# A change to a kernel

A Trainium2 kernel in raw Bass. Each change is traced through the code before it is run; then its result is given, and at the end why.

## The inputs

From the reference program:

~~~python
kernel_name = 'mk_adj_resnorm_d2_adj_r2_4db42d'
_drawn_inputs = setup_inputs
def setup_inputs(seed: int=0):
    np.random.seed(seed)
    _w = jnp.asarray
    def _rec_inputs():
        import jax
        import jax.numpy as jnp
        _gk = jax.random.key(seed)
        x = -0.0002928 + 1 * jax.random.normal(jax.random.fold_in(_gk, 1), (4096, 256), jnp.float32)
        _w = (1.0 + jnp.arange(4096, dtype=jnp.float32)) ** (-0.5)
        _w = _w / _w.mean()
        _pij = jnp.clip(0.00195312 * _w[:, None] * _w[None, :], 0.0, 1.0)
        _a = jax.random.uniform(jax.random.fold_in(_gk, 2), (4096, 4096)) < _pij
        adj = _a.astype(jnp.int32)
        return (x, adj)
    x, adj = _rec_inputs()
    def _L0_gnn_setup():
        import jax, jax.numpy as jnp
        import numpy as np
        EPS = 1e-08
        key = jax.random.key(seed)
        k1, k2, k3 = jax.random.split(key, 3)
        N, IN_DIM, OUT_DIM = (4096, 256, 256)
        h = jax.random.normal(k1, (N, IN_DIM), dtype=jnp.float32)
        adj = jax.random.randint(k2, (N, N), 0, 2, dtype=jnp.int32)
        W = jax.random.normal(k3, (OUT_DIM, IN_DIM), dtype=jnp.float32) * (1.0 / np.sqrt(IN_DIM))
        return {'h': h, 'adj': adj, 'W': W}
    _L0_gnn_all = _L0_gnn_setup()
    _L0_gnn_in = {k: v for k, v in _L0_gnn_all.items() if k in ('W',)}
    del _L0_gnn_all
    def _L1_gnn_setup():
        import jax, jax.numpy as jnp
        import numpy as np
        N, D_IN, D_OUT = (4096, 256, 256)
        key = jax.random.key(seed)
        ks = jax.random.split(key, 8)
        scale_in = 1.0 / np.sqrt(D_IN)
        scale_cat = 1.0 / np.sqrt(2 * D_OUT)
        return {'x': jax.random.normal(ks[0], (N, D_IN), dtype=jnp.float32), 'adj': jax.random.randint(ks[1], (N, N), 0, 2, dtype=jnp.int32), 'W_self': jax.random.uniform(ks[2], (D_IN, D_OUT), jnp.float32, -scale_in, scale_in), 'b_self': jax.random.uniform(ks[3], (D_OUT,), jnp.float32, -scale_in, scale_in), 'W_nb': jax.random.uniform(ks[4], (D_IN, D_OUT), jnp.float32, -scale_in, scale_in), 'b_nb': jax.random.uniform(ks[5], (D_OUT,), jnp.float32, -scale_in, scale_in), 'W_comb': jax.random.uniform(ks[6], (2 * D_OUT, D_OUT), jnp.float32, -scale_cat, scale_cat), 'b_comb': jax.random.uniform(ks[7], (D_OUT,), jnp.float32, -scale_cat, scale_cat)}
    _L1_gnn_all = _L1_gnn_setup()
    _L1_gnn_in = {k: v for k, v in _L1_gnn_all.items() if k in ('W_self', 'b_self', 'W_nb', 'b_nb', 'W_comb', 'b_comb')}
    del _L1_gnn_all
    return {'x': x, 'adj': adj, 'L0_gnn_W': _L0_gnn_in['W'], 'L1_gnn_W_self': _L1_gnn_in['W_self'], 'L1_gnn_b_self': _L1_gnn_in['b_self'], 'L1_gnn_W_nb': _L1_gnn_in['W_nb'], 'L1_gnn_b_nb': _L1_gnn_in['b_nb'], 'L1_gnn_W_comb': _L1_gnn_in['W_comb'], 'L1_gnn_b_comb': _L1_gnn_in['b_comb']}
def setup_inputs(seed=0):
    import zlib
    import numpy as np
    out = dict(_drawn_inputs(seed))
    spreads = {}
    factors = {'L1_gnn_b_self': 6.225, 'L1_gnn_b_nb': 5.271, 'L1_gnn_b_comb': 3.169}
    for name, (base, spread) in spreads.items():
        noise = np.random.default_rng([zlib.crc32(name.encode()), seed]).standard_normal(out[name].shape)
        drawn = base * np.exp(spread * noise) if base else spread * noise
        out[name] = jnp.asarray(drawn.astype(out[name].dtype))
    for name, factor in factors.items():
        out[name] = (out[name] * factor).astype(out[name].dtype)
    return out
~~~

## The kernel

This version passes the check below. Parts that the changes do not touch are left out, as marked.

~~~python
from contextlib import ExitStack
import concourse.bass as bass
from concourse import mybir
F32, F16, F8, I32, U8 = (mybir.dt.float32, mybir.dt.float16, mybir.dt.float8e4, mybir.dt.int32,
                          mybir.dt.uint8)
ALU = mybir.AluOpType
ACT = mybir.ActivationFunctionType
AX = mybir.AxisListType
P = 128
N, D = 4096, 256
KD = D // P
NB = N // P
GB = 4
G = NB // GB
GW = GB * P
NPAIR = G // 2
HW = GW // 2
STEP_TILES = 2 * GB
DIRECT = {0: 0, 1: 1, 4: 2, 5: 3}
TURNED = {2: (0, 0), 3: (0, 1), 6: (1, 0), 7: (1, 1)}
MGROUP0_STEP = 4
AHEAD = 3
AUG = D + 2
COS_EPS = 1e-8
LN_EPS = 1e-5
UNIT_SCALE = 4096.0
PROB_SCALE = 4096.0
FEAT_RANGE = 16384.0
NORM_SCALE = 2048.0
EPS_MATTERS_BELOW = 0.5
def wait(engine, semaphore, value):
    if not (isinstance(value, int) and value <= 0):
        engine.wait_ge(semaphore, value)
def wait_apart(engine, semaphore, value, passed):
    wait(engine, semaphore, value)
    if not isinstance(value, int):
        engine.sem_inc(passed, 1)
def tiles_before(a):
    pairs = sum(G - 1 - k for k in range(a))
    return GB * a + STEP_TILES * pairs, GB * (a + pairs), (GB * a + STEP_TILES * pairs) // 2
class Steps:
    def __init__(self, engine, semaphore, base):
        self.engine, self.semaphore, self.base, self.count = engine, semaphore, base, 0
    def step(self, instruction):
        instruction.then_inc(self.semaphore, 1)
        self.count += 1
        return self.base + self.count
    def join(self, value):
        self.engine.wait_ge(self.semaphore, value)
def gnn_program(nc, xT, x, adjT, w0T, w_selfT, b_self, w_nbT, b_nb, w_comb, b_comb, out):
    mask_spill = nc.dram_tensor("mask_spill", [G, P, NB, GW], U8, kind="Internal").ap()
    x1_spill = nc.dram_tensor("x1_spill", [G, P, GB, D], F32, kind="Internal").ap()
    norm_row_dram = nc.dram_tensor("norm_row_dram", [NB, P], F32, kind="Internal").ap()
    xT_v = xT.rearrange("(k p) i -> p k i", p=P)
    x_v = x.rearrange("(g q p) d -> g p q d", q=GB, p=P)
    out_v = out.rearrange("(b p) d -> b p d", p=P)
    adjT_v = adjT.rearrange("(c s p) i -> c p s i", s=GB, p=P)
    adj_diag_v = bass.AP(adjT.tensor, 0, [[N + 1, P], [P * (N + 1), NB]])
    ctx = ExitStack()
    with ctx:
        def sb(name, shape, dt):
            return ctx.enter_context(nc.sbuf_tensor(name, shape, dt))
        def sem(name):
            return ctx.enter_context(nc.semaphore(name))
        big = sb("big", [P, G, GB * (AUG + D) // 2], F32)
        big16 = big[:, :, :].bitcast(F16)
        def wh_of(g):
            return big[:, g, 0:GB * D].rearrange("p (b d) -> p b d", d=D)
        def partial_of(g):
            return big[:, g, 0:GB * (D + 1)].rearrange("p (b d) -> p b d", d=D + 1)
        def x1_hi_of(g):
            return big16[:, g, 0:GB * AUG].rearrange("p (b d) -> p b d", d=AUG)
        def x1_lo_of(g):
            return big16[:, g, GB * AUG:GB * (AUG + D)].rearrange("p (b d) -> p b d", d=D)
# ... lines 75 to 78 left out
        work = sb("work", [P, 8 * GW], F32)
# ... lines 80 to 88 left out
        setup_w = mgroup[:, 0, :].bitcast(F32)
        w_selfT_sb = setup_w[:, 0:KD * D].rearrange("p (k n) -> p k n", k=KD)
        w_nbT_sb = setup_w[:, KD * D:2 * KD * D].rearrange("p (k n) -> p k n", k=KD)
        w_comb_sb = setup_w[:, 2 * KD * D:4 * KD * D].rearrange("p (k n) -> p k n", k=2 * KD)
        norm_bc = mgroup[:, 1, :].bitcast(F32)
        w0T_sb = sb("w0T_sb", [P, KD, D], F32)
        mixw = sb("mixw", [P, 2 * KD, D], F32)
        bias_col = sb("bias_col", [P, 2 * KD], F32)
        agg_rows = sb("agg_rows", [P, 2 * D], F32)
        agg = agg_rows[:, :].rearrange("p (r d) -> p r d", r=2)
        bias_wide = agg_rows[:, :].rearrange("p (k m) -> p k m", k=2 * KD)
        bias_comb = sb("bias_comb", [1, D], F32)
        bias_bc = sb("bias_bc", [P, D], F32)
        ident = sb("ident", [P, P], F32)
        ident16 = sb("ident16", [P, P], F16)
        ones = sb("ones", [P, P], F32)
        xres = sb("xres", [P, GB, D], F32)
        rows = sb("rows", [P, GB, D], F32)
        summed = sb("summed", [P, GB, AUG], F32)
        trT = sb("trT", [P, 2, 2 * KD, P], F32)
        damp = trT[:, :, :, :].rearrange("p r k i -> p r (k i)")
        nsq = sb("nsq", [P, NB], F32)
        nsq_safe = sb("nsq_safe", [P, NB], F32)
        unit_mul = sb("unit_mul", [P, NB], F32)
        rnorm = sb("rnorm", [P, NB], F32)
        norm = sb("norm", [P, NB], F32)
        norm_row = sb("norm_row", [NB, P], F32)
# ... lines 116 to 136 left out
        ps = ctx.enter_context(nc.psum_tensor("ps", [P, 8, GW], F32))
        def wh_ps(slot, b):
            return ps[:, 2 * slot + b // 2, (b % 2) * D:(b % 2 + 1) * D]
        def unitT_ps(slot, half):
            return ps[:, 4 + 2 * half + slot, :].bitcast(F16).rearrange("p (k i) -> p k i", k=KD)
        def score_ps(tile):
            return ps[:, tile % 2, :]
        def turned_ps(u, width):
            return ps[:, 2 + u, 0:width]
        def attn_ps(q, width):
            return ps[:, 4 + q, 0:width]
        def agg_ps(q, width):
            return ps[:, (2 + q) % 4, 0:width]
        def tr_ps(slot):
            return ps[:, 6 + slot, :]
        def dense_ps(slot):
            return ps[:, 4 + slot, 0:D]
# ... lines 154 to 163 left out
        nsq_ready = sem("nsq_ready")
# ... lines 165 to 174 left out
        setup_copied = sem("setup_copied")
        extremes_ready = sem("extremes_ready")
        extremes_turned = sem("extremes_turned")
        norms_copied = sem("norms_copied")
        norm_row_stored = sem("norm_row_stored")
        norm_bc_loaded = sem("norm_bc_loaded")
        scale_row_ready = sem("scale_row_ready")
        scales_done = sem("scales_done")
        scales_ready = sem("scales_ready")
        flag_ready = sem("flag_ready")
        diag_arg_ready = sem("diag_arg_ready")
        diag_exp_ready = sem("diag_exp_ready")
        feat_ready = sem("feat_ready")
# ... lines 188 to 212 left out
        xb_loaded = [sem(f"xb_loaded{i}") for i in range(GB)]
        agg_done = sem("agg_done")
        rdeg_ready = sem("rdeg_ready")
        agg_ready = sem("agg_ready")
        tr_done = sem("tr_done")
        tr_ready = sem("tr_ready")
        dense_done = sem("dense_done")
        dense_read = sem("dense_read")
        y_ready = sem("y_ready")
        y_stored = [sem(f"y_stored{i}") for i in range(GB)]
        block = ctx.enter_context(nc.Block())
        PHASE0_POOL = G * 3
        @block.sync
        def _(sync):
            def load_xT(g):
                sync.dma_start(xT_sb[:, g % 4], xT_v[:, :, g * GW:(g + 1) * GW]).then_inc(xT_loaded[g % 4], 16)
            sync.dma_start(w0T_sb[:, :, :], w0T.rearrange("(k p) n -> p k n", p=P)).then_inc(w0_loaded, 16)
            for g in range(4):
                load_xT(g)
            def load_direct(a, b, m, slot):
                sync.dma_start(adj_sb[:, slot, :].rearrange("p (s i) -> p s i", s=2),
                               adjT_v[b, :, 2 * m:2 * m + 2, a * GW:(a + 1) * GW]).then_inc(adj_loaded[slot], 16)
            def load_turned(a, b, h, slot):
                sync.dma_start(adj_sb[:, slot, :].rearrange("p (s i) -> p s i", s=GB),
                               adjT_v[a, :, :, bass.ds(b * GW + h * HW, HW)]).then_inc(adj_loaded[slot], 16)
            def load_unit(a, b, m, slot):
                if m % 2 == 0:
                    load_direct(a, b, m // 2, slot)
                else:
                    load_turned(a, b, m // 2, slot)
            def store_direct(a, b, m, slot):
                sync.dma_start(mask_spill[a, :, bass.ds(b * GB + 2 * m, 2), :],
                               mask[:, slot, :].bitcast(U8).rearrange("p (s i) -> p s i", s=2)).then_inc(mask_stored[slot], 16)
            def store_turned(a, b, h, slot):
                sync.dma_start(mask_spill[b, :, a * GB:(a + 1) * GB, h * HW:(h + 1) * HW],
                               mask[:, slot, :].bitcast(U8).rearrange("p (s i) -> p s i", s=GB)).then_inc(mask_stored[slot], 16)
# ... lines 249 to 267 left out
            def diagonal(a):
                t0, _, u0 = tiles_before(a)
                for m in range(2):
                    slot = (u0 + m) % 4
                    if a + 1 < G:
                        sync.wait_ge(prob_ready, t0 + 2 * m + 2)
                        load_unit(a, a + 1, m + 2, slot)
                    sync.wait_ge(mask_ready, u0 + m + 1)
                    store_direct(a, a, m, slot)
            def pair(a, b, last):
                t0, u0 = tiles_before(a)[0] + GB, tiles_before(a)[2] + 2
                for m in range(4):
                    slot = (u0 + m) % 4
                    wait_apart(sync, prob_ready, (b - a - 1) * STEP_TILES + (t0 + 2 * m + 2), sync_passed)
                    if not last:
                        load_unit(a, b + 1, m, slot)
                    elif m < 2:
                        load_direct(a + 1, a + 1, m, slot)
                    elif a + 2 < G:
                        load_unit(a + 1, a + 2, m - 2, slot)
                    wait_apart(sync, mask_ready, (b - a - 1) * 4 + (u0 + m + 1), sync_passed)
                    if m % 2 == 0:
                        store_direct(a, b, m // 2, slot)
                    else:
                        store_turned(a, b, m // 2, slot)
            def load_mgroup(ig, slot):
                sync.dma_start(mgroup[:, slot, :].bitcast(U8), mask_spill[ig].rearrange("p b i -> p (b i)")).then_inc(mgroup_loaded[slot], 16)
# ... lines 295 to 318 left out
            def load_xb(ig, q):
                sync.dma_start(xres[:, q, :], x1_spill[ig, :, q, :]).then_inc(xb_loaded[q], 16)
            for q in range(GB):
                load_xb(0, q)
            def finish(ig, slot, last_pair):
                for q in range(GB):
                    wait_apart(sync, y_ready, ig * GB + q + 1, sync_passed)
                    sync.dma_start(out_v[ig * GB + q], rows[:, q, :]).then_inc(y_stored[q], 16)
                    if not (last_pair and slot == 1):
                        load_xb(ig + 1, q)
                if not last_pair:
                    load_mgroup(ig + 2, slot)
# ... lines 331 to 338 left out
        def _(pool):
            pool.memset(ident[:, :], 0.0).then_inc(consts_cleared, 1)
            pool.memset(ident16[:, :], 0.0).then_inc(consts_cleared, 1)
            pool.memset(ones[:, :], 1.0).then_inc(ones_ready, 1)
            pool.memset(tiny[:, :], 1e-36)
            pool.memset(unit_scale[:, :], UNIT_SCALE)
            pool.memset(ln_eps[:, :], LN_EPS)
            pool.memset(minus_half[:, :], -0.5).then_inc(ones_ready, 1)
            pool.wait_ge(consts_cleared, 2)
            for m in (ident, ident16):
                pool.affine_select(out=m[:, :], in_=m[:, :], compare_op=ALU.not_equal, fill=1.0, base=0,
                                   pattern=[[-1, P]], channel_multiplier=1).then_inc(consts_ready, 1)
            pool.wait_ge(ones_ready, 2)
            def norms(g):
                cols = slice(g * GB, (g + 1) * GB)
                pool.wait_ge(nsq_ready, g + 1)
                pool.tensor_tensor(nsq_safe[:, cols], nsq[:, cols], tiny[:, :], ALU.add).then_inc(pool_step, 1)
                pool.wait_ge(pool_step, g * 3 + 1)
                pool.tensor_tensor(rnorm[:, cols], nsq_safe[:, cols], minus_half[:, :], ALU.pow).then_inc(pool_step, 1)
                pool.wait_ge(pool_step, g * 3 + 2)
                pool.tensor_tensor(norm[:, cols], nsq[:, cols], rnorm[:, cols], ALU.mult).then_inc(pool_step, 1)
                pool.wait_ge(pool_step, g * 3 + 3)
                pool.tensor_tensor(unit_mul[:, cols], rnorm[:, cols], unit_scale[:, :], ALU.mult).then_inc(norm_ready, 1)
            for g in range(G):
                norms(g)
            def inv_std(b, q):
                pool.wait_ge(moments_ready, b + 1)
                pool.tensor_tensor(var_eps[:, q:q + 1], meanvar[:, q, 1:2], ln_eps[:, :], ALU.add).then_inc(pool_step, 1)
                pool.wait_ge(pool_step, PHASE0_POOL + 1 + b)
                pool.tensor_tensor(rstd[:, q:q + 1], var_eps[:, q:q + 1], minus_half[:, 0:1], ALU.pow).then_inc(rstd_ready, 1)
            with pool.Fori(0, 2 * G) as ig:
                for q in range(GB):
                    inv_std(ig * GB + q, q)
        @block.scalar
        def _(act):
            def squares(g):
                act.wait_ge(wh_copied, g + 1)
                wait(act, nsq_ready, g)
                for b in range(GB):
                    ins = act.activation(rows[:, b, :], wh_of(g)[:, b, :], ACT.Square,
                                         accum_out=nsq[:, g * GB + b:g * GB + b + 1])
                ins.then_inc(nsq_ready, 1)
            def unitT_out(g):
                act.wait_ge(unitT_done, g + 1)
                act.activation(unitT_hi[:, :, g * GW:(g + 1) * GW], unitT_ps(g % 2, 0), ACT.Copy).then_inc(unitT_hi_ready, 1)
            def unit_heads(g):
                act.wait_ge(norm_ready, g + 1)
                wait(act, unitT_done, g - 1)
                for b in range(GB):
                    ins = act.activation(unit[:, g % 2, 0, b, :], wh_of(g)[:, b, :], ACT.Copy,
                                         scale=unit_mul[:, g * GB + b:g * GB + b + 1])
                ins.then_inc(unit_hi_ready, 1)
            squares(0)
            squares(1)
            unit_heads(0)
            def setup_out(n, to, bank, width):
                act.wait_ge(setup_done, n + 1)
                act.activation(to, ps[:, bank, 0:width], ACT.Copy).then_inc(setup_copied, 1)
            for g in range(1, G):
                if g + 1 < G:
                    squares(g + 1)
                unit_heads(g)
                if g == G - 2:
                    setup_out(0, mixw[:, 0:KD, :].rearrange("p k n -> p (k n)"), 3, KD * D)
# ... lines 403 to 407 left out
            def exponentials(t, f, r, since):
                with act.If(eps_matters == 1):
                    wait_apart(act, score_damped, f + 1, act_passed)
                wait_apart(act, score_done, t + 1, act_passed)
                wait(act, prob_ready, t - since + 1)
                act.activation(expo[:, r, :], score_ps(r), ACT.Exp, scale=1.0 / (UNIT_SCALE * UNIT_SCALE)).then_inc(exp_ready, 1)
            def heads(t, s):
                act.wait_ge(prob_ready, t + 1)
                wait(act, attn_done, t - GB + 1)
                act.activation(prob_hi[:, s, :], prob[:, s, :], ACT.Copy, scale=PROB_SCALE).then_inc(prob_hi_ready, 1)
            def unit_mask(u_slot, s, stored):
                wait_apart(act, mask_stored[u_slot], stored, act_passed)
                act.activation(mask[:, u_slot, :], prob[:, s:s + 2, :].rearrange("p r i -> p (r i)"), ACT.Sign,
                               saturate=False).then_inc(mask_ready, 1)
            def diagonal(a):
                t0, f0, u0 = tiles_before(a)
                exponentials(t0, f0, 0, STEP_TILES)
                if a == 0:
                    unitT_out(G - 1)
                for j in range(GB):
                    if j + 1 < GB:
                        exponentials(t0 + j + 1, f0 + j + 1, j + 1, STEP_TILES if j == 0 else STEP_TILES - 2)
                    heads(t0 + j, j)
                    if j % 2:
                        u = u0 + j // 2
                        unit_mask(u % 4, j - 1, 16 * (u // 4))
            def pair(a, b):
                t0, f0, u0 = (first + more for first, more in zip(tiles_before(a), (GB, GB, 2)))
                n = b - a - 1
                tile = lambda j: n * STEP_TILES + (t0 + j)
                exponentials(tile(0), n * GB + f0, 0, GB)
                exponentials(tile(1), n * GB + (f0 + 1), 1, GB)
                for j in range(STEP_TILES):
                    if j == 2:
                        exponentials(tile(4), n * GB + (f0 + 2), 2, GB + 2)
                    heads(tile(j), j % GB)
                    if j == 3:
                        exponentials(tile(5), n * GB + (f0 + 3), 3, GB + 2)
                    if j % 2:
                        m = j // 2
                        unit_mask((u0 + m) % 4, (j - 1) % GB, n * 16 + 16 * ((u0 + m) // 4))
# ... lines 449 to 460 left out
            def mean_and_transposes(b, q):
                slot = q % 2
                act.wait_ge(agg_done, b + 1)
                act.wait_ge(rdeg_ready, b + 1)
                wait(act, tr_done, b - 1)
                act.activation(agg[:, slot, :], agg_ps(q, D), ACT.Copy, scale=rdeg[:, q:q + 1]).then_inc(agg_ready, 1)
                act.wait_ge(tr_done, b + 1)
                wait(act, dense_done, b - 1)
                act.activation(trT[:, slot].rearrange("p k i -> p (k i)"), tr_ps(slot), ACT.Copy).then_inc(tr_ready, 1)
            for q in range(GB):
                mean_and_transposes(q, q)
            with act.Fori(1, G) as ig:
                for q in range(GB):
                    mean_and_transposes(ig * GB + q, q)
        @block.vector
        def _(dve):
            def widen_biases():
                dve.wait_ge(setup_loaded, 16 * 6)
                dve.wait_ge(ones_ready, 2)
                for k in range(2 * KD):
                    ins = dve.tensor_scalar(bias_wide[:, k, :], ones[:, :], bias_col[:, k:k + 1], None, ALU.mult)
                ins.then_inc(bias_wide_ready, 1)
            def copy_wh(g):
                dve.wait_ge(wh_done, g + 1)
                dve.tensor_copy(wh_of(g).rearrange("p (a b) d -> p a (b d)", a=2),
                                ps[:, 2 * (g % 2):2 * (g % 2) + 2, :]).then_inc(wh_copied, 1)
            def unit_tails(g):
                dve.wait_ge(unit_hi_ready, g + 1)
                dve.wait_ge(wh_copied, g + 1)
                for b in range(GB):
                    ins = dve.scalar_tensor_tensor(out=unit[:, g % 2, 1, b, :], in0=wh_of(g)[:, b, :],
                                                   scalar=unit_mul[:, g * GB + b:g * GB + b + 1],
                                                   in1=unit[:, g % 2, 0, b, :], op0=ALU.mult, op1=ALU.subtract)
                ins.then_inc(unit_ready, 1)
            def unitT_out(g):
                dve.wait_ge(unitT_done, g + 1)
                dve.tensor_copy(unitT_lo[:, :, g * GW:(g + 1) * GW], unitT_ps(g % 2, 1)).then_inc(unitT_lo_ready, 1)
# ... lines 498 to 517 left out
            chain.join(chain.step(dve.tensor_reduce(scale_row[0:1, 3:4], ps[0:1, 2, P:2 * P], AX.X, ALU.min)))
            dve.tensor_scalar(eps_flag[0:1, :], scale_row[0:1, 3:4], EPS_MATTERS_BELOW, None, ALU.is_lt).then_inc(flag_ready, 1)
            dve.tensor_copy(norm_row[:, :], ps[0:NB, 2, 2 * P:3 * P]).then_inc(norms_copied, 1)
            dve.wait_ge(scales_done, 1)
# ... lines 522 to 524 left out
            def split_features(g):
                grp = bass.ds(g * GB, GB)
                dve.tensor_scalar(feat_hi[:, grp, 0:D], wh_of(g), scales[:, 0:1], None, ALU.mult).then_inc(feat_hi_step, 1)
                dve.wait_ge(feat_hi_step, g + 1)
                dve.scalar_tensor_tensor(out=feat_lo[:, grp, :], in0=wh_of(g), scalar=scales[:, 0:1],
                                         in1=feat_hi[:, grp, 0:D], op0=ALU.mult, op1=ALU.subtract).then_inc(feat_ready, 1)
            split_features(0)
            unitT_out(G - 2)
            dve.wait_ge(flag_ready, 1)
            eps_matters = dve.value_load(eps_flag[0:1, 0:1], min_val=0, max_val=1)
            def diagonal_weights():
                chain.join(chain.step(dve.tensor_scalar(diag_b[:, :], nsq[:, :], COS_EPS, None, ALU.add)))
                chain.join(chain.step(dve.reciprocal(diag_w[:, :], diag_b[:, :])))
                dve.tensor_tensor(diag_a[:, :], nsq[:, :], diag_w[:, :], ALU.mult).then_inc(diag_arg_ready, 1)
                dve.wait_ge(diag_loaded, 16)
                chain.join(chain.step(dve.tensor_scalar(diag_b[:, :], adj_diag[:, :], 0.0, -PROB_SCALE, ALU.is_gt, ALU.mult)))
                dve.wait_ge(diag_exp_ready, 1)
                chain.join(chain.step(dve.scalar_tensor_tensor(out=diag_w[:, :], in0=diag_b[:, :], scalar=PROB_SCALE,
                                                               in1=diag_e[:, :], op0=ALU.add, op1=ALU.mult)))
            def damping(a, jb, t, f, r):
                with dve.If(eps_matters == 1):
                    dve.wait_ge(norm_bc_loaded, 16)
                    dve.wait_ge(score_done, t + 1)
                    n_i = norm_bc[:, a * GW:(a + 1) * GW]
                    n_j = norm[:, bass.ds(jb, 1)]
                    dve.tensor_scalar(damp[:, 0, :], n_i, n_j, COS_EPS, ALU.mult, ALU.add).then_inc(damp_step, 1)
                    dve.wait_ge(damp_step, f * 3 + 1)
                    dve.reciprocal(damp[:, 1, :], damp[:, 0, :]).then_inc(damp_step, 1)
                    dve.wait_ge(damp_step, f * 3 + 2)
                    dve.scalar_tensor_tensor(out=damp[:, 0, :], in0=n_i, scalar=n_j, in1=damp[:, 1, :],
                                             op0=ALU.mult, op1=ALU.mult).then_inc(damp_step, 1)
                    dve.wait_ge(damp_step, f * 3 + 3)
                    dve.tensor_tensor(score_ps(r), score_ps(r), damp[:, 0, :], ALU.mult).then_inc(score_damped, 1)
            def mask_direct(t, f, r, s, u, u_slot, loaded):
                dve.wait_ge(exp_ready, f + 1)
                dve.wait_ge(adj_loaded[u_slot], loaded)
                wait(dve, prob_hi_ready, t - GB + 1)
                wait(dve, mask_ready, u - 1)
                dve.scalar_tensor_tensor(out=prob[:, s, :], in0=adj_sb[:, u_slot, (s % 2) * GW:(s % 2 + 1) * GW], scalar=0.0,
                                         in1=expo[:, r, :], op0=ALU.is_gt, op1=ALU.mult).then_inc(prob_ready, 1)
            def mask_turned(t, s, u, u_slot, loaded):
                dve.wait_ge(score_done, t + 1)
                dve.wait_ge(adj_loaded[u_slot], loaded)
                wait(dve, prob_hi_ready, t - GB + 1)
                wait(dve, mask_ready, u - 1)
                dve.scalar_tensor_tensor(out=prob[:, s, :], in0=adj_sb[:, u_slot, (s % 2) * GW:(s % 2 + 1) * GW], scalar=0.0,
                                         in1=score_ps(s), op0=ALU.is_gt, op1=ALU.mult).then_inc(prob_ready, 1)
            def tails(t, s):
                dve.wait_ge(prob_hi_ready, t + 1)
                dve.wait_ge(prob_ready, t + 1)
                dve.scalar_tensor_tensor(out=prob_lo[:, s, :], in0=prob[:, s, :], scalar=PROB_SCALE, in1=prob_hi[:, s, :],
                                         op0=ALU.mult, op1=ALU.subtract).then_inc(prob_lo_ready, 1)
# ... lines 577 to 585 left out
            def attention_out(a, t):
                dve.wait_ge(attn_done, t + 1)
                for q in range(GB):
                    dve.scalar_tensor_tensor(out=summed[:, q, 0:D + 1], in0=feat_hi[:, a * GB + q, 0:D + 1],
                                             scalar=diag_w[:, a * GB + q:a * GB + q + 1], in1=attn_ps(q, D + 1),
                                             op0=ALU.mult, op1=ALU.add).then_inc(attn_copied, 1)
            def softmax_scale(a):
                dve.wait_ge(attn_copied, (a + 1) * GB)
                if a:
                    chain.join(chain.step(dve.tensor_tensor(summed[:, :, 0:D + 1], summed[:, :, 0:D + 1], partial_of(a), ALU.add)))
                chain.join(chain.step(dve.reciprocal(rsum[:, :], summed[:, :, D])))
                chain.join(chain.step(dve.tensor_scalar(rsum_s[:, :], rsum[:, :], scales[:, 1:2], None, ALU.mult)))
            def residual(a, q):
                chain.join(chain.step(dve.scalar_tensor_tensor(
                    out=summed[:, q, 0:D], in0=feat_lo[:, a * GB + q, :], scalar=diag_w[:, a * GB + q:a * GB + q + 1],
                    in1=summed[:, q, 0:D], op0=ALU.mult, op1=ALU.add)))
                if q == 0:
                    dve.wait_ge(xres_loaded, (a + 1) * 16)
                dve.scalar_tensor_tensor(out=summed[:, q, 0:D], in0=summed[:, q, 0:D], scalar=rsum_s[:, q:q + 1],
                                         in1=xres[:, q, :], op0=ALU.mult, op1=ALU.add).then_inc(summed_ready, 1)
            def moments(a, q):
                dve.wait_ge(summed_ready, a * GB + q + 1)
                chain.join(chain.step(dve.bn_stats(stats[:, q, :], summed[:, q, 0:D])))
                dve.bn_aggr(meanvar[:, q, :], stats[:, q, :]).then_inc(moments_ready, 1)
            def normalised(a, q):
                dve.wait_ge(rstd_ready, a * GB + q + 1)
                if q == 0:
                    wait(dve, x1_stored, a * 16)
                    dve.memset(x1_hi_of(a)[:, :, D:D + 1], 1.0).then_inc(x1_ones_ready, 1)
                dve.tensor_scalar(rows[:, q, :], summed[:, q, 0:D], meanvar[:, q, 0:1],
                                  rstd[:, q:q + 1], ALU.subtract, ALU.mult).then_inc(rows_ready, 1)
            def split_x1(a, q):
                dve.wait_ge(rows_ready, a * GB + q + 1)
                chain.join(chain.step(dve.tensor_scalar(x1_hi_of(a)[:, q, 0:D], rows[:, q, :], NORM_SCALE, None, ALU.mult)))
                dve.scalar_tensor_tensor(out=x1_lo_of(a)[:, q, :], in0=rows[:, q, :], scalar=NORM_SCALE,
                                         in1=x1_hi_of(a)[:, q, 0:D], op0=ALU.mult, op1=ALU.subtract).then_inc(x1_ready, 1)
# ... lines 622 to 631 left out
            def diagonal(a, between):
                t0, f0, u0 = tiles_before(a)
                for j in range(GB):
                    u = u0 + j // 2
                    if j == GB - 1 and a:
                        turned_out(a - 1, G - 1, 1, t0 - 1)
                    damping(a, a * GB + j, t0 + j, f0 + j, j)
                    mask_direct(t0 + j, f0 + j, j, j, u, u % 4, 16 * (u // 4 + 1))
                    if a == 0 and j == 0:
                        unitT_out(G - 1)
                    if j:
                        tails(t0 + j - 1, j - 1)
                    if between and 0 < a < G - 1 and j < GB - 1:
                        between.pop(0)()
                tails(t0 + GB - 1, GB - 1)
            def pair(a, b, first, between):
                t0, f0, u0 = (before + more for before, more in zip(tiles_before(a), (GB, GB, 2)))
                n = b - a - 1
                tile = lambda j: n * STEP_TILES + (t0 + j)
                if a == 0:
                    split_features(b)
                for j in range(STEP_TILES):
                    u = u0 + j // 2
                    loaded = n * 16 + 16 * (u // 4 + 1)
                    if j == 3 and not first:
                        turned_out(a, b - 1, 1, tile(-1))
                    if j == 7:
                        turned_out(a, b, 0, tile(3))
                    if j in DIRECT:
                        r = DIRECT[j]
                        damping(a, b * GB + r, tile(j), n * GB + (f0 + r), r)
                        mask_direct(tile(j), n * GB + (f0 + r), r, j % GB, n * 4 + u, u % 4, loaded)
                    else:
                        mask_turned(tile(j), j % GB, n * 4 + u, u % 4, loaded)
                    if j:
                        tails(tile(j - 1), (j - 1) % GB)
                    if between and j != 3:
                        between.pop(0)()
                        if a == G - 2:
                            between.pop(0)()
                tails(tile(STEP_TILES - 1), GB - 1)
            between = []
            for a in range(G):
                diagonal(a, between)
                if a == 0:
                    diagonal_weights()
                unrolled = list(range(a + 1, G - 1))[:2 if a else 1]
                for b in unrolled:
                    pair(a, b, b == a + 1, between)
                if a + 1 + len(unrolled) < G - 1:
                    with dve.Fori(a + 1 + len(unrolled), G - 1) as b:
                        pair(a, b, False, None)
                if a < G - 1:
                    pair(a, G - 1, a == G - 2, between)
                for piece in between:
                    piece()
# ... lines 688 to 693 left out
            def invert_degree(b, q):
                dve.wait_ge(agg_done, b + 1)
                wait(dve, agg_ready, b - GB + 1)
                dve.tensor_scalar(deg[:, q:q + 1], agg_ps(q, D + 1)[:, D:D + 1], 1.0, NORM_SCALE,
                                  ALU.max, ALU.mult).then_inc(deg_step, 1)
                dve.wait_ge(deg_step, b + 1)
                dve.reciprocal(rdeg[:, q:q + 1], deg[:, q:q + 1]).then_inc(rdeg_ready, 1)
            def dense_out(b, ig, q):
                steps = Steps(dve, dve_step, b * 2 + after_layer0)
                dve.wait_ge(dense_done, b + 1)
                dve.tensor_tensor(summed[:, q, 0:D], dense_ps(q % 2), bias_bc[:, :], ALU.add).then_inc(dense_read, 1)
                dve.wait_ge(dense_read, b + 1)
                dve.wait_ge(xb_loaded[q], (ig + 1) * 16)
                steps.join(steps.step(dve.scalar_tensor_tensor(
                    out=summed[:, q, 0:D], in0=summed[:, q, 0:D], scalar=0.0, in1=xres[:, q, :], op0=ALU.max, op1=ALU.add)))
                wait_apart(dve, dve_step, steps.step(dve.bn_stats(stats[:, q, :], summed[:, q, 0:D])), dve_passed)
                dve.bn_aggr(meanvar[:, q, :], stats[:, q, :]).then_inc(moments_ready, 1)
            def finish(b, ig, q):
                dve.wait_ge(rstd_ready, NB + b + 1)
                wait(dve, y_stored[q], ig * 16)
                dve.tensor_scalar(rows[:, q, :], summed[:, q, 0:D], meanvar[:, q, 0:1], rstd[:, q:q + 1],
                                  ALU.subtract, ALU.mult).then_inc(y_ready, 1)
            dve.wait_ge(setup_copied, 3)
            def layer1_group(ig, first):
                if first:
                    for q in range(GB):
                        invert_degree(q, q)
                for q in range(GB):
                    b = ig * GB + q
                    if not first:
                        invert_degree(b, q)
                    if first and q == 1:
                        dve.wait_ge(x1_stored, 16 * G)
                    if q:
                        finish(b - 1, ig, q - 1)
                    elif not first:
                        finish(b - 1, ig - 1, GB - 1)
                    dense_out(b, ig, q)
            layer1_group(0, True)
            with dve.Fori(1, G) as ig:
                layer1_group(ig, False)
            finish(NB - 1, G - 1, GB - 1)
        @block.tensor
        def _(pe):
            def project(g):
                pe.wait_ge(xT_loaded[g % 4], 16 * (g // 4 + 1))
                wait(pe, wh_copied, g - 1)
                for b in range(GB):
                    for k in range(KD):
                        ins = pe.matmul(wh_ps(g % 2, b), xT_sb[:, g % 4, k, b * P:(b + 1) * P], w0T_sb[:, k, :],
                                        start=(k == 0), stop=(k == KD - 1))
                ins.then_inc(wh_done, 1)
            def turn_units(g):
                pe.wait_ge(unit_ready, g + 1)
                wait(pe, unitT_hi_ready, g - 1)
                wait(pe, unitT_lo_ready, g - 1)
                for half in range(2):
                    for b in range(GB):
                        for k in range(KD):
                            ins = pe.transpose(unitT_ps(g % 2, half)[:, k, b * P:(b + 1) * P],
                                               unit[:, g % 2, half, b, k * P:(k + 1) * P], ident16[:, :])
                ins.then_inc(unitT_done, 1)
# ... lines 756 to 776 left out
            def combine(part, w, bank):
                for h in range(KD):
                    for k in range(KD):
                        ins = pe.matmul(ps[:, bank, h * D:(h + 1) * D], w[:, k, h * P:(h + 1) * P],
                                        w_comb_sb[:, part * KD + k, :], start=(k == 0), stop=(k == KD - 1))
                ins.then_inc(setup_done, 1)
# ... lines 783 to 813 left out
            def add_up(acc, s, cols, jb, start, stop):
                pe.matmul(acc(D + 1), prob_hi[:, s, cols], feat_hi[:, jb, 0:D + 1], start=start, stop=False)
                pe.matmul(acc(D), prob_hi[:, s, cols], feat_lo[:, jb, :], start=False, stop=False)
                return pe.matmul(acc(D + 1), prob_lo[:, s, cols], feat_hi[:, jb, 0:D + 1], start=False, stop=stop)
            def attend_direct(a, jb, t, s, start, stop):
                pe.wait_ge(prob_lo_ready, t + 1)
                for q in range(GB):
                    if start:
                        wait(pe, attn_copied, (a - 1) * GB + q + 1)
                    ins = add_up(lambda w: attn_ps(q, w), s, slice(q * P, (q + 1) * P), jb, start, stop)
                ins.then_inc(attn_done, 1)
# ... lines 825 to 856 left out
            def diagonal(a):
                t0 = tiles_before(a)[0]
                if a == 0:
                    pe.wait_ge(feat_ready, 1)
                for j in range(GB):
                    ahead(a, None, j, False)
                    attend_direct(a, a * GB + j, t0 + j, j, j == 0, a == G - 1 and j == GB - 1)
            def pair(a, b, last):
                t0 = tiles_before(a)[0] + GB
                halves = 2 * sum(G - 1 - k for k in range(a))
                n = b - a - 1
                if a == 0:
                    pe.wait_ge(feat_ready, b + 1)
                    if isinstance(b, int) and b == 1:
                        pe.wait_ge(setup_copied, 3)
                for j in range(STEP_TILES):
                    ahead(a, b, j, last)
                    t = n * STEP_TILES + (t0 + j)
                    if j in DIRECT:
                        attend_direct(a, b * GB + DIRECT[j], t, j % GB, False, last and j == 5)
                    else:
                        h, qp = TURNED[j]
                        attend_turned(a, t, j % GB, qp, n * 4 + 2 * (halves + h))
# ... lines 880 to 885 left out
                    with pe.Fori(max(a + 1, 2), G - 1) as b:
                        pair(a, b, False)
                if a < G - 1:
                    pair(a, G - 1, True)
            pe.wait_ge(prob_ready, G * NB)
            pe.wait_ge(turned_copied, G * (G - 1) * 2)
            def add_neighbours(slot, q, blocks, tails):
                for jb in blocks:
                    lhsT = mgroup[:, slot, jb * GW + q * P:jb * GW + (q + 1) * P]
                    pe.matmul(agg_ps(q, D + 1), lhsT, x1_hi_of(jb // GB)[:, jb % GB, 0:D + 1], start=(jb == 0), stop=False)
                    ins = pe.matmul(agg_ps(q, D), lhsT, x1_lo_of(jb // GB)[:, jb % GB, :], start=False, stop=(jb == NB - 1))
                    if jb in tails:
                        tails[jb]()
                return ins
# ... lines 900 to 910 left out
            def aggregate(pair, b, ig, q, slot, tails):
                if q == 0:
                    pe.wait_ge(mgroup_loaded[slot], pair * 16 + 16)
                wait_apart(pe, agg_ready, b - GB + 1, pe_passed)
                add_neighbours(slot, q, range(NB), tails).then_inc(agg_done, 1)
            def turn(b, ig, q):
                pe.wait_ge(agg_ready, b + 1)
                pe.wait_ge(xb_loaded[q], (ig + 1) * 16)
                wait(pe, tr_ready, b - 1)
                slot = q % 2
                for k in range(KD):
                    pe.transpose(tr_ps(slot)[:, k * P:(k + 1) * P], xres[:, q, k * P:(k + 1) * P], ident[:, :])
                for k in range(KD):
                    ins = pe.transpose(tr_ps(slot)[:, (KD + k) * P:(KD + k + 1) * P], agg[:, slot, k * P:(k + 1) * P], ident[:, :])
                ins.then_inc(tr_done, 1)
            def dense(b, ig, q):
                pe.wait_ge(tr_ready, b + 1)
                wait(pe, dense_read, b - 1)
                for k in range(2 * KD):
                    ins = pe.matmul(dense_ps(q % 2), trT[:, q % 2, k, :], mixw[:, k, :], start=(k == 0), stop=(k == 2 * KD - 1))
                ins.then_inc(dense_done, 1)
            def spread(*blocks):
                work = [lambda part=part, block=block: part(*block) for block in blocks for part in (turn, dense)]
                return {6 + n * (NB - 8) // len(work): piece for n, piece in enumerate(work)}
            def layer1_pair(pair, first):
                for half in range(2):
                    ig = pair * 2 + half
                    if first and half == 0:
                        first_group()
                        continue
                    for q in range(GB):
                        b = ig * GB + q
                        if first and q == 0:
                            tails = spread((0, 0, 0), (1, 0, 1), (2, 0, 2))
                        elif first and q == 1:
                            tails = spread((3, 0, 3), (4, 1, 0))
                        else:
                            before = (b - 1, ig, q - 1) if q else (b - 1, ig - 1, GB - 1)
                            tails = spread(before)
                        aggregate(pair, b, ig, q, half, tails)
# ... lines 951 to 955 left out
def kernel(x, adj, L0_gnn_W, L1_gnn_W_self, L1_gnn_b_self, L1_gnn_W_nb, L1_gnn_b_nb, L1_gnn_W_comb, L1_gnn_b_comb):
# ... lines 957 to 972 left out
    args = [nc.dram_tensor(name, a.shape, mybir.dt.from_np(a.dtype), kind="ExternalInput").ap()
            for name, a in arrays.items()]
    out = nc.dram_tensor("out", (N, D), F32, kind="ExternalOutput").ap()
# ... lines 976 to 979 left out
~~~

## The check

Each version is built for the chip and then run in the instruction-level simulator with its race detector on. The run must end, and the outputs must be finite and agree with the reference within bounds. A version can fail by a data race, a semaphore race, a deadlock, NaN or inf, wrong values, a read of memory that it has not written, or a refusal by the build. The simulator fills memory that was never written with NaN and refuses most reads of bytes that still belong to an earlier tile. The race detector takes semaphore waits and drains, with what follows from them, as order. Queue order serves between TensorE's matmuls and transposes, except in the row-tile case below; on another engine it does not order a compute instruction's write after an earlier compute instruction's read, whatever the distance. It also counts as data races, when nothing orders them, two engines on one PSUM bank and 32-partition quadrant, reads included; two matmuls from different row tiles of one tiling mode into one bank and quadrant; and two Pool instructions in which different Q7 cores both read or both write the same 16 partitions, the cores being counted from each operand's start partition. A wait on an engine's compute instruction covers its earlier compute instructions. Most reads of SBUF or PSUM bytes last written under another tensor's name are refused, padding included.

## Change 1, to the kernel above

~~~diff
--- before.py
+++ after.py
@@ -50,6 +50,7 @@
 def gnn_program(nc, xT, x, adjT, w0T, w_selfT, b_self, w_nbT, b_nb, w_comb, b_comb, out):
     mask_spill = nc.dram_tensor("mask_spill", [G, P, NB, GW], U8, kind="Internal").ap()
     x1_spill = nc.dram_tensor("x1_spill", [G, P, GB, D], F32, kind="Internal").ap()
+    mix_extremes_dram = nc.dram_tensor("mix_extremes_dram", [P, 2], F32, kind="Internal").ap()
     norm_row_dram = nc.dram_tensor("norm_row_dram", [NB, P], F32, kind="Internal").ap()
     xT_v = xT.rearrange("(k p) i -> p k i", p=P)
     x_v = x.rearrange("(g q p) d -> g p q d", q=GB, p=P)
@@ -92,7 +93,8 @@
         w_comb_sb = setup_w[:, 2 * KD * D:4 * KD * D].rearrange("p (k n) -> p k n", k=2 * KD)
         norm_bc = mgroup[:, 1, :].bitcast(F32)
         w0T_sb = sb("w0T_sb", [P, KD, D], F32)
-        mixw = sb("mixw", [P, 2 * KD, D], F32)
+        mixw_hi = sb("mixw_hi", [P, 2 * KD, D], F16)
+        mixw_lo = sb("mixw_lo", [P, 2 * KD, D], F16)
         bias_col = sb("bias_col", [P, 2 * KD], F32)
         agg_rows = sb("agg_rows", [P, 2 * D], F32)
         agg = agg_rows[:, :].rearrange("p (r d) -> p r d", r=2)
@@ -105,8 +107,13 @@
         xres = sb("xres", [P, GB, D], F32)
         rows = sb("rows", [P, GB, D], F32)
         summed = sb("summed", [P, GB, AUG], F32)
-        trT = sb("trT", [P, 2, 2 * KD, P], F32)
-        damp = trT[:, :, :, :].rearrange("p r k i -> p r (k i)")
+        mixw = rows
+        damp = sb("damp", [P, 2, GW], F32)
+        tr_split = damp[:, :, :].bitcast(F16).rearrange("p r (h k i) -> p r h k i", h=2, k=2 * KD)
+        mix_extremes = sb("mix_extremes", [P, 2], F32)
+        mix_extremes_bc = w0T_sb[:, 0, 0:2 * P]
+        mix_max = sb("mix_max", [P, 3], F32)
+        mix_scales = sb("mix_scales", [P, 3], F32)
         nsq = sb("nsq", [P, NB], F32)
         nsq_safe = sb("nsq_safe", [P, NB], F32)
         unit_mul = sb("unit_mul", [P, NB], F32)
@@ -178,6 +185,10 @@
         norms_copied = sem("norms_copied")
         norm_row_stored = sem("norm_row_stored")
         norm_bc_loaded = sem("norm_bc_loaded")
+        mix_extremes_ready = sem("mix_extremes_ready")
+        mix_extremes_stored = sem("mix_extremes_stored")
+        mix_extremes_loaded = sem("mix_extremes_loaded")
+        mixw_ready = sem("mixw_ready")
         scale_row_ready = sem("scale_row_ready")
         scales_done = sem("scales_done")
         scales_ready = sem("scales_ready")
@@ -216,6 +227,7 @@
         agg_ready = sem("agg_ready")
         tr_done = sem("tr_done")
         tr_ready = sem("tr_ready")
+        tr_lo_ready = sem("tr_lo_ready")
         dense_done = sem("dense_done")
         dense_read = sem("dense_read")
         y_ready = sem("y_ready")
@@ -361,6 +373,10 @@
                 pool.tensor_tensor(unit_mul[:, cols], rnorm[:, cols], unit_scale[:, :], ALU.mult).then_inc(norm_ready, 1)
             for g in range(G):
                 norms(g)
+            pool.wait_ge(mix_extremes_ready, 1)
+            pool.dma_start(mix_extremes_dram[:, :], mix_extremes[:, :]).then_inc(mix_extremes_stored, 16)
+            pool.wait_ge(mix_extremes_stored, 16)
+            pool.dma_start(mix_extremes_bc, mix_extremes_dram.rearrange("p e -> (p e)").partition_broadcast(P)).then_inc(mix_extremes_loaded, 16)
             def inv_std(b, q):
                 pool.wait_ge(moments_ready, b + 1)
                 pool.tensor_tensor(var_eps[:, q:q + 1], meanvar[:, q, 1:2], ln_eps[:, :], ALU.add).then_inc(pool_step, 1)
@@ -393,6 +409,7 @@
             unit_heads(0)
             def setup_out(n, to, bank, width):
                 act.wait_ge(setup_done, n + 1)
+                act.wait_ge(nsq_ready, G)
                 act.activation(to, ps[:, bank, 0:width], ACT.Copy).then_inc(setup_copied, 1)
             for g in range(1, G):
                 if g + 1 < G:
@@ -466,7 +483,8 @@
                 act.activation(agg[:, slot, :], agg_ps(q, D), ACT.Copy, scale=rdeg[:, q:q + 1]).then_inc(agg_ready, 1)
                 act.wait_ge(tr_done, b + 1)
                 wait(act, dense_done, b - 1)
-                act.activation(trT[:, slot].rearrange("p k i -> p (k i)"), tr_ps(slot), ACT.Copy).then_inc(tr_ready, 1)
+                act.activation(tr_split[:, slot, 0].rearrange("p k i -> p (k i)"), tr_ps(slot), ACT.Copy,
+                               scale=NORM_SCALE).then_inc(tr_ready, 1)
             for q in range(GB):
                 mean_and_transposes(q, q)
             with act.Fori(1, G) as ig:
@@ -541,6 +559,23 @@
                 dve.wait_ge(diag_exp_ready, 1)
                 chain.join(chain.step(dve.scalar_tensor_tensor(out=diag_w[:, :], in0=diag_b[:, :], scalar=PROB_SCALE,
                                                                in1=diag_e[:, :], op0=ALU.add, op1=ALU.mult)))
+            def weight_extremes():
+                dve.wait_ge(setup_copied, 2)
+                flat = mixw[:, :, :].rearrange("p k n -> p (k n)")
+                dve.reduce_max(mix_extremes[:, 0:1], flat, AX.X)
+                dve.tensor_reduce(mix_extremes[:, 1:2], flat, AX.X, ALU.min).then_inc(mix_extremes_ready, 1)
+            def split_weights():
+                dve.wait_ge(mix_extremes_loaded, 16)
+                dve.reduce_max(mix_max[:, 0:1], mix_extremes_bc, AX.X)
+                chain.join(chain.step(dve.tensor_reduce(mix_max[:, 1:2], mix_extremes_bc, AX.X, ALU.min)))
+                chain.join(chain.step(dve.scalar_tensor_tensor(out=mix_max[:, 2:3], in0=mix_max[:, 1:2], scalar=-1.0,
+                                                               in1=mix_max[:, 0:1], op0=ALU.mult, op1=ALU.max)))
+                chain.join(chain.step(dve.tensor_scalar(mix_scales[:, 1:2], mix_max[:, 2:3], 1e-30, 1.0 / FEAT_RANGE, ALU.max, ALU.mult)))
+                dve.tensor_scalar(mix_scales[:, 2:3], mix_scales[:, 1:2], 1.0 / NORM_SCALE, None, ALU.mult)
+                chain.join(chain.step(dve.reciprocal(mix_scales[:, 0:1], mix_scales[:, 1:2])))
+                chain.join(chain.step(dve.tensor_scalar(mixw_hi[:, :, :], mixw[:, :, :], mix_scales[:, 0:1], None, ALU.mult)))
+                dve.scalar_tensor_tensor(out=mixw_lo[:, :, :], in0=mixw[:, :, :], scalar=mix_scales[:, 0:1],
+                                         in1=mixw_hi[:, :, :], op0=ALU.mult, op1=ALU.subtract).then_inc(mixw_ready, 1)
             def damping(a, jb, t, f, r):
                 with dve.If(eps_matters == 1):
                     dve.wait_ge(norm_bc_loaded, 16)
@@ -675,9 +710,12 @@
                 diagonal(a, between)
                 if a == 0:
                     diagonal_weights()
+                    weight_extremes()
                 unrolled = list(range(a + 1, G - 1))[:2 if a else 1]
                 for b in unrolled:
                     pair(a, b, b == a + 1, between)
+                if a == 0:
+                    split_weights()
                 if a + 1 + len(unrolled) < G - 1:
                     with dve.Fori(a + 1 + len(unrolled), G - 1) as b:
                         pair(a, b, False, None)
@@ -698,10 +736,15 @@
                                   ALU.max, ALU.mult).then_inc(deg_step, 1)
                 dve.wait_ge(deg_step, b + 1)
                 dve.reciprocal(rdeg[:, q:q + 1], deg[:, q:q + 1]).then_inc(rdeg_ready, 1)
-            def dense_out(b, ig, q):
+            def block_out(b, ig, q):
+                dve.wait_ge(tr_ready, b + 1)
+                dve.scalar_tensor_tensor(out=tr_split[:, q % 2, 1].rearrange("p k i -> p (k i)"), in0=tr_ps(q % 2), scalar=NORM_SCALE,
+                                         in1=tr_split[:, q % 2, 0].rearrange("p k i -> p (k i)"),
+                                         op0=ALU.mult, op1=ALU.subtract).then_inc(tr_lo_ready, 1)
                 steps = Steps(dve, dve_step, b * 2 + after_layer0)
                 dve.wait_ge(dense_done, b + 1)
-                dve.tensor_tensor(summed[:, q, 0:D], dense_ps(q % 2), bias_bc[:, :], ALU.add).then_inc(dense_read, 1)
+                dve.scalar_tensor_tensor(out=summed[:, q, 0:D], in0=dense_ps(q % 2), scalar=mix_scales[:, 2:3],
+                                         in1=bias_bc[:, :], op0=ALU.mult, op1=ALU.add).then_inc(dense_read, 1)
                 dve.wait_ge(dense_read, b + 1)
                 dve.wait_ge(xb_loaded[q], (ig + 1) * 16)
                 steps.join(steps.step(dve.scalar_tensor_tensor(
@@ -728,7 +771,7 @@
                         finish(b - 1, ig, q - 1)
                     elif not first:
                         finish(b - 1, ig - 1, GB - 1)
-                    dense_out(b, ig, q)
+                    block_out(b, ig, q)
             layer1_group(0, True)
             with dve.Fori(1, G) as ig:
                 layer1_group(ig, False)
@@ -889,6 +932,7 @@
                     pair(a, G - 1, True)
             pe.wait_ge(prob_ready, G * NB)
             pe.wait_ge(turned_copied, G * (G - 1) * 2)
+            pe.wait_ge(mixw_ready, 1)
             def add_neighbours(slot, q, blocks, tails):
                 for jb in blocks:
                     lhsT = mgroup[:, slot, jb * GW + q * P:jb * GW + (q + 1) * P]
@@ -917,6 +961,7 @@
                 pe.wait_ge(agg_ready, b + 1)
                 pe.wait_ge(xb_loaded[q], (ig + 1) * 16)
                 wait(pe, tr_ready, b - 1)
+                wait(pe, tr_lo_ready, b - 1)
                 slot = q % 2
                 for k in range(KD):
                     pe.transpose(tr_ps(slot)[:, k * P:(k + 1) * P], xres[:, q, k * P:(k + 1) * P], ident[:, :])
@@ -925,12 +970,20 @@
                 ins.then_inc(tr_done, 1)
             def dense(b, ig, q):
                 pe.wait_ge(tr_ready, b + 1)
+                pe.wait_ge(tr_lo_ready, b + 1)
                 wait(pe, dense_read, b - 1)
                 for k in range(2 * KD):
-                    ins = pe.matmul(dense_ps(q % 2), trT[:, q % 2, k, :], mixw[:, k, :], start=(k == 0), stop=(k == 2 * KD - 1))
+                    hi, lo = tr_split[:, q % 2, 0, k, :], tr_split[:, q % 2, 1, k, :]
+                    pe.matmul(dense_ps(q % 2), hi, mixw_hi[:, k, :], start=(k == 0), stop=False)
+                    pe.matmul(dense_ps(q % 2), hi, mixw_lo[:, k, :], start=False, stop=False)
+                    ins = pe.matmul(dense_ps(q % 2), lo, mixw_hi[:, k, :], start=False, stop=(k == 2 * KD - 1))
                 ins.then_inc(dense_done, 1)
             def spread(*blocks):
-                work = [lambda part=part, block=block: part(*block) for block in blocks for part in (turn, dense)]
+                turns = [lambda block=block: turn(*block) for block in blocks]
+                products = [lambda block=block: dense(*block) for block in blocks]
+                work = [part for step in zip([None] + products, turns + [None]) for part in step if part]
+                if len(blocks) > 1:
+                    work[1], work[2] = work[2], work[1]
                 return {6 + n * (NB - 8) // len(work): piece for n, piece in enumerate(work)}
             def layer1_pair(pair, first):
                 for half in range(2):
~~~

### Trace

1. The diff, hunk by hunk.
 - A DRAM tensor `mix_extremes_dram` [128,2] is added.
 - `mixw` as its own F32 tensor gives way to `mixw_hi` and `mixw_lo` in F16.
 - `mixw = rows`. `trT` goes, `damp` becomes its own tensor, and `tr_split` is its F16 view. `mix_extremes_bc` lies in `w0T_sb`. `mix_extremes`, `mix_max` and `mix_scales` are new.
 - Semaphores `mix_extremes_ready/stored/loaded`, `mixw_ready` and `tr_lo_ready` are new.
 - Pool: two DMAs after `norms`.
 - ACT: `setup_out` waits `nsq_ready`; the `trT` copy becomes the scaled F16 head.
 - DVE: `weight_extremes` and `split_weights` are added; `dense_out` becomes `block_out`, with a tail write.
 - PE: waits on `mixw_ready` and `tr_lo_ready`, three matmuls per k, and a new order in `spread`.

2. Sizes. `mixw` took 4·256·4 = 4096 bytes per partition; the two F16 tensors take 2·2048. `trT` took 4096 and `damp` takes 2·512·4 = 4096. The remaining additions are 8+12+12 bytes. `tr_split`: 2·1024 F16 elements split as h=2, k=4, i=128, which is 1024. The shapes fit.

3. Does `mixw` in `rows` collide with `squares`? `squares` writes `rows` on ACT up to g = 7. At g = G-2 = 6, `squares(7)` is issued first, then `setup_out(0, ...)`, which waits `nsq_ready >= 8`. That wait covers the last Square write, so the copy follows it. The other two `setup_out` calls are among omitted lines, but the function carries the same wait.

4. Does layer 0 overwrite `rows` before the weights are split? `normalised(0,0)` writes `rows` on DVE after `dve.wait_ge(rstd_ready, 1)`. That count comes from Pool after `moments_ready`, which a later DVE `bn_aggr` raises. `between` is empty at a = 0, so `split_weights()` precedes those moments. Waiting on `moments_ready` covers the earlier reads of `rows`, and the wait on `rstd_ready` brings that order back to DVE.

5. The extremes. DVE waits `setup_copied >= 2`, writes columns 0 and 1, and increments on the second; the Pool wait covers both. The store completes at 16 before the broadcast load is issued, as the Trainium skill's page on DMA requires for dependent DMAs. The load lands in `w0T_sb[:, 0, 0:256]`; PE's last `project` reads are covered because DVE waited `wh_done` in `copy_wh` before raising `mix_extremes_ready`. The reader, `split_weights`, uses the same tensor name. Pool's later `inv_std` is first needed after this point, so its queue does not stop anyone.

6. The arithmetic. Scale 0 is 16384/max|w|, so heads stay within 16384 in F16. Features are scaled by 2048: a normalised row of 256 elements is bounded by 16, giving 32768, below the F16 maximum. The product carries 2048·scale0, and `mix_scales[:, 2:3]` is the inverse. The column-2 write is covered by the following reciprocal's `chain.join`. Values look right.

7. The head and tail buffers. For b = 2, slot 0: ACT writes after `dense_done >= 1`; dense(0) had waited `tr_lo_ready >= 1`, so DVE's read of head 0 is over. DVE writes tail 2 after waiting `dense_done >= 1` in `block_out(0)`. Bank 6+slot is read by ACT, then by DVE after `tr_ready`; `turn(2)` waits `tr_ready >= 1` and `tr_lo_ready >= 1`. No PSUM overlap there. Accumulation in `dense_ps` starts once, at k = 0, and ends at k = 3.

8. The order from `spread`. For three blocks, the zip gives t0, d0, t1, d1, t2, d2; swapping places 1 and 2 gives t0, t1, d0, d1, t2, d2. During `aggregate` of b = 4: t1 needs `agg_ready >= 2`. DVE inverted degrees 0 to 3 before any `block_out`, so `rdeg_ready` reaches 4 without a product. ACT passes `tr_done >= 1`, writes head 0, then makes agg 1. t1 runs, then d0 after tail 0. d1 needs tail 1, issued after `block_out(0)` got `dense_done >= 1` from d0. t2 and d2 follow likewise. This batch runs through.

9. The next call is `spread((3, 0, 3), (4, 1, 0))`, during `aggregate` of b = 5. Plain order is t3, d3, t4, d4; after the swap it is t3, t4, d3, d4, at jb = 6, 12, 18, 24. Can t4 run before d3?
 - t4 is `turn(4, 1, 0)`: `pe.wait_ge(agg_ready, b + 1)`, meaning 5.
 - The fifth `agg_ready` is ACT's `mean_and_transposes` for b = 4, after `act.wait_ge(rdeg_ready, b + 1)`, meaning 5.
 - The fifth `rdeg_ready` is DVE's `invert_degree(4, 0)`. `layer1_group(0, True)` inverts only 0 to 3; block 4 is inverted in the first trip of `dve.Fori(1, G)`.
 - That trip begins after group 0's last call, `block_out(3, 0, 3)`, which holds `dve.wait_ge(dense_done, b + 1)`, meaning 4.
 - The fourth `dense_done` is d3 on PE, placed after t4 in its queue.
 So PE at t4 waits for ACT, ACT for DVE, and DVE for d3 behind t4.

10. Could another increment open the ring? `agg_ready`, `rdeg_ready` and `dense_done` each have one printed producer, raised once per block: at that point 4, 4 and 3. PE reorders only weight loads past running matmuls, per the Trainium skill's page on the TensorE; a semaphore wait in its stream is not passed. Before the change, d3 preceded t4, so `dense_done` reached 4 first. `first_group` and the call of `layer1_pair` are not fully printed, but the `first and q == 1` branch fixes these tails.

11. Remaining places: single-block `spread` has `len(blocks) == 1`, so no swap, and t then d runs as before. `pe.wait_ge(mixw_ready, 1)` is met back in layer 0.

12. Weighing. The buffers reused by name and the PSUM reads are ordered by waits that are printed. The ring in step 9 does not depend on timing or data: every schedule reaches it in the second aggregation of layer 1's second group. The forecast is that the run stops there with PE, ACT and DVE waiting on one another.

Verdict before the run: it deadlocks (chance of passing: 3 in 100).

### Result

The version deadlocked.

~~~text
DeadlockException: Deadlock detected!
simulate(): machine quiescent with 7 timeline(s) still parked — deadlock:
  Core 0: DVE waits for PE, PE waits for ACT, ACT waits for DVE.
  The program has branches, so an instruction said to be still to come may never run.
  Core 0: DVE is stuck at I-7370 (TensorScalarPtr, kernel.py:746): dense_done (Sem186) is 3 and must be >= 4. PE I-12029 (Matmult, kernel.py:979) would add 1, but comes 30 instructions after I-11997, where PE is stuck; 12 more instructions would add to it.
  Core 0: PE is stuck at I-11997 (EventSemaphore, just before kernel.py:967): agg_ready (Sem182) is 4 and must be >= 5. ACT I-2851 (Activation, kernel.py:483) would add 1, but comes 1 instruction after I-2849, where ACT is stuck; 3 more instructions would add to it.
  Core 0: ACT is stuck at I-2849 (RegisterAlu, just before kernel.py:483): rdeg_ready (Sem181) is 4 and must be >= 5. DVE I-7393 (Reciprocal, kernel.py:738) would add 1, but comes 10 instructions after I-7370, where DVE is stuck; 3 more instructions would add to it.
  Core 0: SP is stuck at I-826 (EventSemaphore, just before kernel.py:338): y_ready (Sem188) is 3 and must be >= 4. DVE I-7402 (TensorScalarPtr, kernel.py:757) would add 1, but comes 13 instructions after I-7370, where DVE is stuck; 4 more instructions would add to it.
  Core 0: PL is stuck at I-1050 (TensorTensor, kernel.py:382): moments_ready (Sem163) is 35 and must be >= 36. DVE I-7377 (BNStatsAggregate, kernel.py:753) would add 1, but comes 4 instructions after I-7370, where DVE is stuck; 4 more instructions would add to it.
~~~

## Trying a fix

Step 9 found it: DVE at `dense_done` 3 of 4 is `block_out(3, 0, 3)`, PE at `agg_ready` 4 of 5 is `turn(4, 1, 0)`, ACT at `rdeg_ready` 4 of 5 is block 4. The swap must spare the pair crossing groups 0 and 1.

~~~diff
--- before.py
+++ after.py
@@ -983,5 +983,5 @@
                 products = [lambda block=block: dense(*block) for block in blocks]
                 work = [part for step in zip([None] + products, turns + [None]) for part in step if part]
-                if len(blocks) > 1:
+                if len(blocks) > 2:
                     work[1], work[2] = work[2], work[1]
                 return {6 + n * (NB - 8) // len(work): piece for n, piece in enumerate(work)}
~~~

The two-block call now yields t3, d3, t4, d4, so `dense_done` reaches 4 before PE waits for `agg_ready` 5. The three-block call keeps its swap, which the run got past; single blocks are unchanged. No count, buffer or space total moves. The remaining risk is a race or a wrong value in the new F16 split that the deadlock hid; the printed waits and ranges make that the less likely outcome. Chance of passing: 85 in 100.

The patched version passed the check.

The run confirms that with dense 3 ahead of turn 4 the program ends with agreeing outputs and no race; the patched version was not run on a chip. The patch cures the ring and adds no wait. It gives up the swap in the two-block call and keeps the three-block one. Another place, untested, is DVE: `invert_degree(4, 0)` could stand ahead of `block_out(3, 0, 3)`.

## Why change 1 failed

The deciding rule comes from the code: on an in-order queue a wait must not stand ahead of work that its own producer needs. Before the change `spread` listed turn then dense for each block, which kept that order across the group boundary. A chip would hang too, since the Trainium skill's page on debugging hangs lists unsatisfiable semaphore waits as a cause; a chip was not run.

The trace in hindsight. The forecast of a deadlock was right, and steps 9 and 10 decided it; their counts agree with the message. Step 10 noted that `first_group` was not fully printed; the result shows that no unseen line opened the ring. Step 8's claim that the three-block swap runs through is supported by the failing run, which got past it, and by the patched version, which keeps it. Steps 3 to 7 named no second fault, and the patched version passes with all the code they examined.

To carry over. When software-pipelined parts are reordered on one queue, trace each moved wait back through every engine, and at loop-group boundaries check whether its producer first needs a part now placed later. A swap safe for blocks whose inputs were prepared in advance can close a ring at the first block that was not.
